# A change to a kernel

A Trainium2 kernel in raw Bass. Each change is traced through the code before it is run; then its result is given, and at the end why.

## The inputs

The reference program's inputs, by name, type and shape:

~~~text
x: float32 [12500, 48]
src: int32 [200000]
dst: int32 [200000]
edge_attr_32: float32 [200000, 32]
edge_attr_48: float32 [200000, 48]
L0_gnn_W1: float32 [128, 128]
L0_gnn_b1: float32 [128]
L0_gnn_W2: float32 [128, 48]
L0_gnn_b2: float32 [48]
L1_gnn_eps: float32 [1]
~~~

## The kernel

This version passes the check below. Parts that the changes do not touch are left out, as marked.

~~~python
from contextlib import ExitStack
import concourse.bass as bass
from concourse import mybir
F32 = mybir.dt.float32
F32R = mybir.dt.float32r
I32 = mybir.dt.int32
U32 = mybir.dt.uint32
ALU = mybir.AluOpType
ACT = mybir.ActivationFunctionType
AX = mybir.AxisListType
N = 12500
D = 48
DE = 32
H = 128
E = 200000
P = 128
TILES = 4
GE = P * TILES
UNROLL = 4
WIN = 48
GROUPS = -(-E // GE)
ITERS = -(-GROUPS // UNROLL)
LAST = GROUPS - 1 - (ITERS - 1) * UNROLL
SLOTS = ITERS * UNROLL
EPAD = SLOTS * GE
HALVES = SLOTS // 2
CHUNKS = 10
CN = N // CHUNKS
CB = 10
NP = CN // CB
PAIRS = SLOTS // 2
PARTS = 2
PICKS = 3
HB = CB // 2
PIECES = 2 * CHUNKS
EARLY = CHUNKS - 1
NORM_ITER = ITERS - 1 - 2 * EARLY
ACCW = P * ITERS
XROWS = N + 1
TROWS = -(-(XROWS + P) // P) * P
NORM_EPS = 1e-5
UNITS = [(m, c) for m in range(PICKS) for c in range(CHUNKS)]
SHARES = (UNITS[0:8], UNITS[8:15], UNITS[15:23], UNITS[23:30])
ROUND = 1.5 * 2 ** 23
assert CHUNKS * NP * CB == N and NP <= P and ACCW >= N and ITERS <= P and CB * D <= GE and WIN + D + DE == P
assert TROWS // P * D <= ACCW and UNROLL * GE + SLOTS * TILES <= PIECES * HB * D
def build(nc, x, xT, src_tiles, dst_tiles, dst_groups, e32, e48, w1, w2, b1, b2, eps, ident, iota, center, normed,
          src_rows, src_columns, places, earlier, spare, out):
    ctx = ExitStack()
    with ctx:
        def sb(name, shape, dt=F32):
            return ctx.enter_context(nc.sbuf_tensor(name, shape, dt))
        def pb(name, shape, dt=F32):
            return ctx.enter_context(nc.psum_tensor(name, shape, dt))
        def sem(name):
            return ctx.enter_context(nc.semaphore(name))
        def sems(name, n):
            return [sem(f"{name}{k}") for k in range(n)]
        x1_dram = nc.dram_tensor("x1_dram", (N, D), F32, kind="Internal").ap()
        table = [nc.dram_tensor(f"table{n}_dram", (TROWS, D), F32, kind="Internal").ap() for n in range(2)]
        ident_sb = sb("ident_sb", [P, P])
        iota_sb = sb("iota_sb", [P, WIN])
# ... lines 63 to 82 left out
        rel = sb("rel", [P, SLOTS, TILES])
        idx = sb("idx", [P, UNROLL, TILES], U32)
        edge = sb("edge", [P, UNROLL, TILES, P])
        e48_sb = sb("e48_sb", [P, UNROLL, TILES, D])
# ... lines 87 to 90 left out
        pre1 = sb("pre1", [P, 2, TILES, D])
        msg = sb("msg", [P, 2, TILES, D])
        places_sb = sb("places_sb", [NP, CHUNKS])
        at_place = sb("at_place", [NP, PICKS, CHUNKS, P], F32R)
        col_place = sb("col_place", [P, SLOTS + UNROLL])
        col_rest = sb("col_rest", [P, SLOTS])
        place_col = sb("place_col", [P, PICKS])
        picked = sb("picked", [P, D, CB])
# ... lines 99 to 102 left out
        staged = sb("staged", [D, CN])
# ... lines 104 to 116 left out
        earlier_sb = sb("earlier_sb", [P, P])
        spare_sb = sb("spare_sb", [P, 1])
        same = sb("same", [P, P])
        same_earlier = sb("same_earlier", [P, P])
        n_earlier = sb("n_earlier", [P, 1])
        to_spare = sb("to_spare", [P, 1])
        target = sb("target", [P, 1], U32)
        addend = sb("addend", [P, D])
        ps_t = [pb(f"ps_t{k}", [P, GE]) for k in range(2)]
        ps_h = [pb(f"ps_h{k}", [H, GE]) for k in range(2)]
        ps_awin = pb("ps_a", [P, H])
        ps_a = ps_awin[0:WIN, :]
        ps_m = pb("ps_m", [P, TILES, D])
        ps_s = pb("ps_s", [D, WIN])
        ps_nodes = pb("ps_nodes", [P, GE])
        ps_picked = [ps[:, 0:CB * D] for ps in (*ps_h, ps_t[0])]
        ps_place = [ps_t[1][0:NP, 0:P], ps_m[0:NP, :, :].rearrange("p t f -> p (t f)")[:, 0:P], ps_awin[0:NP, 0:P]]
        ps_row, ps_merged = ps_t[1][:, 0:P], ps_h[1][:, 0:D]
        s_dst_g = sem("s_dst_g")
        s_dst_t = sem("s_dst_t")
        s_ident = sem("s_ident")
        s_normed = sem("s_normed")
        s_const = sem("s_const")
        s_set = sem("s_set")
        s_table = sem("s_table")
        s_spread = sem("s_spread")
        s_wide = sem("s_wide")
        s_windows = sem("s_windows")
        s_n_wide = sem("s_n_wide")
        s_known = sem("s_known")
        s_prologue = sem("s_prologue")
        s_general = sem("s_general")
        s_passed = sem("s_passed")
        s_xT = sem("s_xT")
        s_x = sem("s_x")
        s_x1 = sem("s_x1")
        s_out = sem("s_out")
        N_CONST = 16
        def layer_sems(n):
            per_slot = {"idx": 2, "edges": 2, "window": UNROLL, "rows": UNROLL}
            counts = ("onehot", "awin", "stat", "trans", "edgeT", "pre", "h", "msgp", "sum", "msg", "seg", "acc",
                      "parts", "zeroed", "column", "row", "places", "ten", "picked", "staged", "nodes",
                      "resid", "square", "var", "std", "rstd", "norm")
            return {**{w: sems(f"s{n}_{w}", k) for w, k in per_slot.items()}, **{w: sem(f"s{n}_{w}") for w in counts}}
        def general_sems(n):
            counts = ("zeroed", "table", "idx", "edges", "dst", "rows", "trans", "edgeT", "pre", "h", "msgp", "sum",
                      "msg", "row", "same", "merged", "addend", "added", "step")
            return {w: sem(f"g{n}_{w}") for w in counts}
        S0, S1 = layer_sems(0), layer_sems(1)
        G0, G1 = general_sems(0), general_sems(1)
        block = ctx.enter_context(nc.Block())
        def wait_group(eng, s, i, u, back=0):
            if isinstance(i, int) and UNROLL * i + u - back < 0:
                return
            eng.wait_ge(s, i * UNROLL + (u - back + 1))
        def wait_count(eng, s, h, per, n):
            if isinstance(h, int) and per * h + n <= 0:
                return
            eng.wait_ge(s, h * per + n)
        def peeled(eng, body, count):
            body(0)
            with eng.Fori(1, count) as i:
                body(i)
        def layer(eng, body):
            body(0, None)
            with eng.Fori(1, NORM_ITER) as i:
                body(i, None)
            with eng.Fori(0, EARLY) as c:
                for h in range(2):
                    body(c * 2 + (NORM_ITER + h), (c, h))
            body(ITERS - 1, None)
        def number(piece, after=0):
            return piece[0] * 2 + (piece[1] + after)
        def gathered(S, u):
            return TILES - 1 if S is S1 and u < PICKS else TILES
        def groups_of(i):
            return range(LAST + 1 if last_iteration(i) else UNROLL)
        def first_iteration(i):
            return isinstance(i, int) and i == 0
        def last_iteration(i):
            return isinstance(i, int) and i == ITERS - 1
        def first_group(i, u):
            return first_iteration(i) and u == 0
        def last_group(i, u):
            return last_iteration(i) and u == LAST
        def by_width(eng, general, windowed):
            eng.wait_ge(s_known, 2)
            wide_groups = eng.value_load(n_wide_i[0:1, 0:1], min_val=0, max_val=SLOTS)
            with eng.If(wide_groups > 0):
                general()
            with eng.Else():
                windowed()
        FIRST_SPREAD = ((0, 0), (0, 1), (0, 2), (1, 0), (1, 1))
        def spread_in(i, u):
            return ((i + 1, 2), (i + 2, 0), (i + 2, 1))[u]
        def one(t, piece):
            return t[:, bass.ds(number(piece), 1)]
        def nodes_in_psum(piece):
            bank = ps_t[0] if isinstance(piece[0], int) and piece[1] else ps_nodes
            return bank[0:NP, 0:HB * D].unsqueeze(1)
        def chunks_of(nodes):
            return nodes.rearrange("p (c h) n -> p c (h n)", h=2)
        def by_chunk(sums):
            return sums[0:D, 0:N].rearrange("d (c n) -> d c n", c=CHUNKS)
        def by_node(dram):
            return dram.rearrange("(c p k) f -> p c (k f)", c=CHUNKS, p=NP)
        def store_chunk(sp, n, c):
            S, dram, nodes, done = ((S0, x1_dram, feats, s_x1), (S1, out, resid, s_out))[n]
            sp.wait_ge(S["norm"], number((c, 1), 1))
            sp.dma_start(by_node(dram)[:, bass.ds(c, 1)], chunks_of(nodes)[:, bass.ds(c, 1)]).then_inc(done, 16)
        @block.sync
        def _(sp):
            def load_idx(done, i, h, slot):
                sp.dma_start(idx[:, slot:slot + 2, :].rearrange("p g t -> p (g t)"),
                             src_tiles[:, bass.ds(i * (UNROLL * TILES) + h * 2 * TILES, 2 * TILES)]).then_inc(done, 16)
            def next_idx(S, gathered_in, i, h):
                for u in (2 * h, 2 * h + 1):
                    sp.wait_ge(S["rows"][u], gathered_in * (16 * gathered(S, u)) + 16 * gathered(S, u))
                load_idx(S["idx"][h], i, h, 2 * h)
            def load_e32(done, half, slot):
                sp.dma_start(edge[:, slot:slot + 2, :, 2 * D:P].rearrange("p g t f -> p (g t) f"),
                             e32[bass.ds(half, 1), :, :].rearrange("a p (t f) -> (a p) t f", f=DE)).then_inc(done, 16)
            def load_e48(done, half, slot):
                sp.dma_start(e48_sb[:, slot:slot + 2, :, :].rearrange("p g t f -> p (g t f)"),
                             e48[bass.ds(half, 1), :, :].rearrange("a p n -> (a p) n")).then_inc(done, 16)
            load_idx(S0["idx"][0], 0, 0, 0)
            sp.dma_start(dst_g, dst_groups).then_inc(s_dst_g, 16)
            load_idx(S0["idx"][1], 0, 1, 2)
            sp.dma_start(dst_t, dst_tiles).then_inc(s_dst_t, 16)
            def loads0(i, c):
                for u in groups_of(i):
# ... lines 248 to 253 left out
                    first = sp.value_load(base_row[0:1, bass.ds(i * UNROLL + u, 1)], min_val=0, max_val=N - WIN)
                    sp.dma_start(x_win[:, u, :], xT[:, bass.ds(first, WIN)]).then_inc(S0["window"][u], 16)
                if not last_iteration(i):
                    next_idx(S0, i, i + 1, 0)
                if c is not None:
                    store_chunk(sp, 0, c)
            def loads1(i, c):
                for h in range(2):
                    wait_group(sp, S1["sum"], i, 2 * h + 1, back=UNROLL)
                    load_e48(S1["edges"][h], i * 2 + h, 2 * h)
                    if h == 0 and not first_iteration(i):
                        next_idx(S1, i - 1, i, 1)
                if first_iteration(i):
                    store_chunk(sp, 0, EARLY)
                if not last_iteration(i):
                    next_idx(S1, i, i + 1, 0)
                if c is not None:
                    store_chunk(sp, 1, c)
            def loads_and_stores(loads):
                with sp.Fori(1, NORM_ITER + 2) as i:
                    loads(i, None)
                with sp.Fori(0, EARLY - 1) as c:
                    loads(c * 2 + (NORM_ITER + 2), c)
                    loads(c * 2 + (NORM_ITER + 3), None)
                loads(ITERS - 1, EARLY - 1)
            def windowed():
                loads0(0, None)
                loads_and_stores(loads0)
                sp.wait_ge(S0["trans"], GROUPS)
                load_idx(S1["idx"][0], 0, 0, 0)
                load_idx(S1["idx"][1], 0, 1, 2)
                loads1(0, None)
                loads_and_stores(loads1)
                store_chunk(sp, 1, EARLY)
                sp.wait_ge(s_x1, 16 * CHUNKS)
                sp.wait_ge(s_out, 16 * CHUNKS)
            def general_layer(G, n):
                def loads(h):
                    wait_count(sp, G["added"], h, 32 * TILES, 0)
                    sp.dma_start(idx[:, 0:2, :].rearrange("p g t -> p (g t)"),
                                 src_tiles[:, bass.ds(h * 2 * TILES, 2 * TILES)]).then_inc(G["idx"], 16)
                    (load_e48 if n else load_e32)(G["edges"], h, 0)
                sp.wait_ge(G["zeroed"], 1)
                sp.dma_start(table[n].rearrange("(p r) f -> p (r f)", p=P), zero_table).then_inc(G["table"], 16)
                peeled(sp, loads, HALVES)
                sp.wait_ge(G["added"], 16 * TILES * SLOTS)
                sp.wait_ge(G["table"], 16)
                sp.dma_start(chunks_of(resid), by_node(table[n][0:N, :])).then_inc(G["table"], 16)
            def general():
                for u in range(UNROLL):
                    sp.wait_ge(S0["rows"][u], 16 * TILES)
                sp.dma_start(chunks_of(feats), by_node(x[0:N, :])).then_inc(s_x, 16)
                general_layer(G0, 0)
                for c in range(CHUNKS):
                    store_chunk(sp, 0, c)
                sp.wait_ge(s_x1, 16 * CHUNKS)
                general_layer(G1, 1)
                for c in range(CHUNKS):
                    store_chunk(sp, 1, c)
                sp.wait_ge(s_out, 16 * CHUNKS)
            by_width(sp, general, windowed)
        @block.gpsimd
        def _(pool):
            def gather(cols, rows_of, index, done):
                pool.indirect_dma_start(out=cols, out_offset=None, in_=rows_of,
                                        in_offset=bass.IndirectOffsetOnAxis(ap=index, axis=0)).then_inc(done, 16)
            def gathers(S, rows_of, read, i):
                for u in groups_of(i):
                    pool.wait_ge(S["idx"][u // 2], i * 16 + 16)
                    wait_group(pool, S[read], i, u, back=UNROLL)
                    pool.sem_inc(s_passed, 1)
                    for t in range(gathered(S, u)):
                        gather(edge[:, u, t, D:2 * D], rows_of, idx[:, u, t:t + 1], S["rows"][u])
            gathers(S0, x, "trans", 0)
            def windowed():
                def others(S, rows_of, read):
                    with pool.Fori(1, ITERS - 1) as i:
                        gathers(S, rows_of, read, i)
                    gathers(S, rows_of, read, ITERS - 1)
                others(S0, x, "trans")
                pool.wait_ge(s_x1, 16 * CHUNKS)
                gathers(S1, x1_dram, "sum", 0)
                others(S1, x1_dram, "sum")
# ... lines 337 to 354 left out
            def general():
                for u in range(UNROLL):
                    pool.wait_ge(S0["rows"][u], 16 * TILES)
                general_layer(G0, 0)
                pool.wait_ge(s_x1, 16 * CHUNKS)
                general_layer(G1, 1)
            by_width(pool, general, windowed)
        @block.scalar
        def _(act):
            act.dma_start(ident_sb[:, :], ident).then_inc(s_ident, 16)
            act.dma_start(normed_sb[:, :], normed).then_inc(s_normed, 16)
            for dst, src in ((iota_sb[:, :], iota), (w1_dst[:, :], w1[0:D, :]), (w2_sb[:, :], w2), (b1_sb[:, :], b1),
                             (places_sb[:, :], places), (src_all, src_tiles),
                             (b2_sb[:, :], b2.to_broadcast([P, D])), (res_scale[:, :], eps.to_broadcast([P, 1])),
                             (center_sb[:, :], center), (w_full[:, :], w1), (earlier_sb[:, :], earlier),
                             (spare_sb[:, :], spare)):
                act.dma_start(dst, src).then_inc(s_const, 16)
            for u in range(UNROLL):
                act.dma_start(w_edge[D:P, u, :], w1[D:P, :]).then_inc(s_const, 16)
            act.dma_start(acc[0:D, 0:N], xT).then_inc(s_xT, 16)
            act.wait_ge(s_const, 16 * N_CONST)
            def squares(S, slot, centred):
                nc.scalar.activation(square[:, slot:slot + 1, :], centred, ACT.Square).then_inc(S["square"], 1)
            def deviations(S, c):
                act.wait_ge(S["var"], number(c, 1))
                nc.scalar.activation(one(std, c), one(var, c), ACT.Sqrt, bias=norm_eps[0:NP, :], scale=1.0 / D).then_inc(S["std"], 1)
            def squares_of_sums(n, S, c):
                act.wait_ge(S["resid" if n else "nodes"], number(c, 1))
                squares(S, c[1], one(resid, c) if n else nodes_in_psum(c))
            def norm_steps_after(n, S, i, c, u):
                if c is not None and c[1] == 0 and u == 0:
                    act.wait_ge(S["acc"], i * UNROLL)
                    nc.scalar.activation(staged[:, :].unsqueeze(1), by_chunk(acc)[:, bass.ds(c[0], 1), :],
                                         ACT.Copy).then_inc(S["staged"], 1)
            def steps0(i, c):
                for u in groups_of(i):
                    wait_group(act, S0["pre"], i, u, back=2)
                    wait_group(act, S0["trans"], i, u)
                    nc.scalar.activation(edgeT[:, u % 2, :], ps_t[u % 2][:, :], ACT.Copy).then_inc(S0["edgeT"], 1)
                    if c is not None and u == 2:
                        squares_of_sums(0, S0, c)
                    if c is not None and u == 3:
                        deviations(S0, c)
                    wait_group(act, S0["pre"], i, u, back=UNROLL)
                    wait_group(act, S0["awin"], i, u)
                    nc.scalar.activation(w_edge[0:WIN, u, :], ps_a[:, :], ACT.Copy).then_inc(S0["stat"], 1)
                    wait_group(act, S0["msgp"], i, u, back=2)
                    wait_group(act, S0["pre"], i, u)
                    nc.scalar.activation(hT[:, u % 2, :], ps_h[u % 2][:, :], ACT.Relu, bias=b1_sb[:, :]).then_inc(S0["h"], 1)
                    norm_steps_after(0, S0, i, c, u)
            def place_column(j, m):
                if not isinstance(j, int) or j >= 1:
                    act.wait_ge(S1["row"], j * PICKS + (m - PICKS + 1))
                nc.scalar.activation(place_col[:, m:m + 1], col_place[:, bass.ds(j * UNROLL + m, 1)], ACT.Copy).then_inc(S1["column"], 1)
            def steps1(i, c):
                for u in groups_of(i):
                    if u < PICKS and not last_iteration(i):
                        place_column(*spread_in(i, u))
                    if c is not None and u == 3:
                        squares_of_sums(1, S1, c)
                    wait_group(act, S1["seg"], i, u, back=2)
                    wait_group(act, S1["sum"], i, u)
                    nc.scalar.activation(msg[:, u % 2, :, :], pre1[:, u % 2, :, :], ACT.Relu).then_inc(S1["msg"], 1)
                    norm_steps_after(1, S1, i, c, u)
                    if c is not None and u == 3:
                        deviations(S1, c)
            def windowed():
                for n, S, steps in ((0, S0, steps0), (1, S1, steps1)):
                    layer(act, steps)
                    for h in range(2):
                        squares_of_sums(n, S, (EARLY, h))
                    for h in range(2):
                        deviations(S, (EARLY, h))
                    if n == 0:
                        for j, m in FIRST_SPREAD:
                            place_column(j, m)
            def norm(S):
                for m in range(PIECES + 1):
                    if m < PIECES:
                        if m >= 2:
                            act.wait_ge(S["var"], m - 1)
                        act.wait_ge(S["resid"], m + 1)
                        squares(S, m % 2, one(resid, divmod(m, 2)))
                    if m >= 1:
                        deviations(S, divmod(m - 1, 2))
            def general_steps0(h):
                for u in range(2):
                    wait_count(act, G0["trans"], h, 2, u + 1)
                    nc.scalar.activation(edgeT[:, 0, :], ps_t[0][:, :], ACT.Copy).then_inc(G0["edgeT"], 1)
                    wait_count(act, G0["pre"], h, 2, u + 1)
                    nc.scalar.activation(hT[:, 0, :], ps_h[0][:, :], ACT.Relu, bias=b1_sb[:, :]).then_inc(G0["h"], 1)
            def general_steps1(h):
                for u in range(2):
                    wait_count(act, G1["sum"], h, 2, u + 1)
                    nc.scalar.activation(msg[:, 0, :, :], pre1[:, 0, :, :], ACT.Relu).then_inc(G1["msg"], 1)
            def general():
                peeled(act, general_steps0, HALVES)
                norm(S0)
                peeled(act, general_steps1, HALVES)
                norm(S1)
            act.wait_ge(s_set, 1)
            nc.scalar.activation(root_eps[:, :], norm_eps[:, :], ACT.Sqrt).then_inc(s_table, 1)
            act.wait_ge(s_table, 1)
            by_width(act, general, windowed)
        @block.tensor
        def _(pe):
# ... lines 461 to 464 left out
            pe.wait_ge(s_wide, 1)
            nc.tensor.matmul(ps_t[1][:, 0:UNROLL], lhsT=ones[:, :], rhs=wide[:, :], start=True, stop=True).then_inc(s_n_wide, 1)
            pe.wait_ge(s_ident, 16)
            pe.wait_ge(s_const, 16 * N_CONST)
            def sum_messages(S, i, u, back):
                wait_group(pe, S["acc"], i, u, back=back + 1)
                wait_group(pe, S["msg"], i, u, back=back)
                v = (u - back) % UNROLL
                for t in range(TILES):
                    last = nc.tensor.matmul(ps_s[:, :], lhsT=msg[:, v % 2, t, :], rhs=edge[:, v, t, 0:WIN],
                                            start=(t == 0), stop=(t == TILES - 1))
                last.then_inc(S["seg"], 1)
            def output_layer(i, u, back):
                v = (u - back) % UNROLL
                wait_group(pe, S0["msg"], i, u, back=back + 1)
                wait_group(pe, S0["h"], i, u, back=back)
                for t in range(TILES):
                    last = nc.tensor.matmul(ps_m[:, t, :], lhsT=hT[:, v % 2, t * P:(t + 1) * P], rhs=w2_sb[:, :],
                                            start=True, stop=True)
                last.then_inc(S0["msgp"], 1)
            def steps0(i, c):
                for u in groups_of(i):
                    pe.wait_ge(S0["window"][u], i * 16 + 16)
                    wait_group(pe, S0["stat"], i, u, back=1)
                    pe.wait_ge(S0["edges"][u // 2], i * 16 + 16)
                    wait_group(pe, S0["onehot"], i, u)
                    wait_group(pe, S0["edgeT"], i, u, back=2)
                    pe.wait_ge(S0["rows"][u], i * (16 * TILES) + 16 * TILES)
                    for t in range(TILES):
                        last = nc.tensor.transpose(ps_t[u % 2][:, t * P:(t + 1) * P], edge[:, u, t, :], ident_sb[:, :])
                    last.then_inc(S0["trans"], 1)
                    nc.tensor.matmul(ps_a[:, :], lhsT=x_win[:, u, :], rhs=w1_dst[:, :], start=True, stop=True).then_inc(S0["awin"], 1)
                    if not first_group(i, u):
                        output_layer(i, u, 1)
                    wait_group(pe, S0["stat"], i, u)
                    wait_group(pe, S0["h"], i, u, back=2)
                    wait_group(pe, S0["edgeT"], i, u)
                    nc.tensor.matmul(ps_h[u % 2][:, :], lhsT=w_edge[:, u, :], rhs=edgeT[:, u % 2, :], start=True, stop=True).then_inc(S0["pre"], 1)
                    if not first_group(i, u):
                        sum_messages(S0, i, u, 1)
                    if c is not None and u == 1:
                        pe.wait_ge(S0["staged"], c[0] + 1)
                        to_nodes(S0, staged[:, :], c)
            def steps1(i, c):
                for u in groups_of(i):
                    wait_group(pe, S1["onehot"], i, u)
                    sum_messages(S1, i, u, 0)
                    if c is not None and u == 1:
                        pe.wait_ge(S1["staged"], c[0] + 1)
                        to_nodes(S1, staged[:, :], c)
                    if not last_iteration(i):
                        if u < PICKS:
                            place_row(*spread_in(i, u))
                        pick_rows(i + 1, SHARES[u])
            def place_row(j, m):
                if not isinstance(j, int) or j >= 1:
                    pe.wait_ge(S1["places"], j * PICKS + (m - PICKS + 1))
                pe.wait_ge(S1["column"], j * PICKS + (m + 1))
                nc.tensor.transpose(ps_place[m], place_col[:, m:m + 1].to_broadcast([P, NP]), ident_sb[:, :]).then_inc(S1["row"], 1)
            def pick_rows(j, units):
                for m, c in units:
                    if c == 0:
                        pe.wait_ge(S1["places"], j * PICKS + (m + 1))
                    for part in range(PARTS):
                        last = nc.tensor.matmul(ps_picked[m], lhsT=at_place[:, m, c, :], rhs=x1_parts[:, c, part, :],
                                                start=(c == 0 and part == 0), stop=(c == CHUNKS - 1 and part == PARTS - 1))
                    if c == CHUNKS - 1:
                        last.then_inc(S1["ten"], 1)
            def to_nodes(S, sums, c):
                for k in range(HB):
                    first = c[1] * HB + k
                    last = nc.tensor.matmul(nodes_in_psum(c)[:, 0, k * D:(k + 1) * D], lhsT=sums[:, first:first + (NP - 1) * CB + 1:CB],
                                            rhs=center_sb[:, :], start=True, stop=True)
                last.then_inc(S["nodes"], 1)
            def last_to_nodes(S):
                pe.wait_ge(S["acc"], GROUPS)
                for h in range(2):
                    to_nodes(S, acc[0:D, EARLY * CN:N], (EARLY, h))
            def windowed():
                layer(pe, steps0)
                output_layer(ITERS - 1, LAST + 1, 1)
                sum_messages(S0, ITERS - 1, LAST + 1, 1)
                last_to_nodes(S0)
                for m in range(PICKS):
                    place_row(0, m)
                pe.wait_ge(S0["parts"], PARTS * PIECES)
                pick_rows(0, UNITS[0:10])
                place_row(1, 0)
                pick_rows(0, UNITS[10:20])
                place_row(1, 1)
                pick_rows(0, UNITS[20:30])
                layer(pe, steps1)
                last_to_nodes(S1)
            def merge_tiles(G, h, u):
                for t in range(TILES):
                    n = u * TILES + t
                    wait_count(pe, G["dst"], h, 2, u + 1)
                    wait_count(pe, G["same"], h, 2 * TILES, n)
                    nc.tensor.transpose(ps_row, dst_f[:, t:t + 1].to_broadcast([P, P]), ident_sb[:, :]).then_inc(G["row"], 1)
                    wait_count(pe, G["addend"], h, 2 * TILES, n)
                    wait_count(pe, G["msg"], h, 2, u + 1)
                    wait_count(pe, G["same"], h, 2 * TILES, n + 1)
                    nc.tensor.matmul(ps_merged, lhsT=same[:, :], rhs=msg[:, 0, t, :], start=True, stop=True).then_inc(G["merged"], 1)
            def general_steps0(h):
                for u in range(2):
                    pe.wait_ge(G0["edges"], h * 16 + 16)
                    wait_count(pe, G0["rows"], h, 64 * TILES, (u + 1) * 32 * TILES)
                    for t in range(TILES):
                        last = nc.tensor.transpose(ps_t[0][:, t * P:(t + 1) * P], edge[:, u, t, :], ident_sb[:, :])
                    last.then_inc(G0["trans"], 1)
                    wait_count(pe, G0["edgeT"], h, 2, u + 1)
                    nc.tensor.matmul(ps_h[0][:, :], lhsT=w_full[:, :], rhs=edgeT[:, 0, :], start=True, stop=True).then_inc(G0["pre"], 1)
                    wait_count(pe, G0["h"], h, 2, u + 1)
                    for t in range(TILES):
# ... lines 579 to 581 left out
            def general_steps1(h):
                for u in range(2):
                    merge_tiles(G1, h, u)
            def general():
                pe.wait_ge(s_known, 2)
                peeled(pe, general_steps0, HALVES)
                peeled(pe, general_steps1, HALVES)
            by_width(pe, general, windowed)
        @block.vector
        def _(dve):
            def linked(s):
                count = [0]
                def link(ins):
                    count[0] += 1
                    ins.then_inc(s, 1)
                    dve.wait_ge(s, count[0])
                return link
# ... lines 599 to 608 left out
            nc.vector.tensor_tensor(spread[:, :, :], ident_sb[0:ITERS, 0:ITERS].unsqueeze(2).to_broadcast([ITERS, ITERS, UNROLL]),
                                    base[:, :].unsqueeze(1).to_broadcast([ITERS, ITERS, UNROLL]), ALU.mult).then_inc(s_spread, 1)
            dve.wait_ge(s_normed, 16)
            nc.vector.tensor_scalar(late[:, :], base[:, :], normed_sb[:, :], None, ALU.is_lt)
            link(nc.vector.tensor_reduce(high[:, :], by_group, AX.X, ALU.max))
            link(nc.vector.tensor_tensor(high[:, :], high[:, :], base[:, :], ALU.subtract))
            nc.vector.scalar_tensor_tensor(wide[:, :], high[:, :], float(WIN), late[:, :], ALU.is_ge, ALU.max).then_inc(s_wide, 1)
            dve.wait_ge(s_windows, 1)
            nc.vector.tensor_copy(base_row[:, :], ps_t[0][0:1, 0:SLOTS]).then_inc(s_known, 1)
            dve.wait_ge(s_n_wide, 1)
            link(nc.vector.tensor_reduce(n_wide[:, :], ps_t[1][0:1, 0:UNROLL], AX.X, ALU.add))
# ... lines 620 to 626 left out
            src_col = src_all.rearrange("p (g t) -> p g t", t=TILES)[:, :, TILES - 1]
            link(nc.vector.memset(col_place[:, :], 0.0))
            link(nc.vector.tensor_scalar(places, src_col, 1.0 / CB, 0.5 / CB - 0.5, ALU.mult, ALU.add))
            link(nc.vector.tensor_scalar(places, places, ROUND, None, ALU.add))
            link(nc.vector.tensor_scalar(col_rest[:, :], places, -ROUND, -float(CB), ALU.add, ALU.mult))
            link(nc.vector.tensor_tensor(col_rest[:, :], col_rest[:, :], src_col, ALU.add))
            def onehot(S, i, u, ahead=0):
                wait_group(dve, S["seg"], i, u, back=UNROLL - ahead)
                for t in range(TILES):
                    last = nc.vector.tensor_scalar(edge[:, (u + ahead) % UNROLL, t, 0:WIN], iota_sb[:, :],
                                                   rel[:, bass.ds(i * UNROLL + u + ahead, 1), t], None, ALU.is_equal)
                last.then_inc(S["onehot"], 1)
            def accumulate(S, i, u, back):
                first = dve.value_load(base_row[0:1, bass.ds(i * UNROLL + (u - back), 1)], min_val=0, max_val=N - WIN)
                wait_group(dve, S["acc"], i, u, back=back + 1)
                wait_group(dve, S["seg"], i, u, back=back)
                nc.vector.tensor_tensor(acc[0:D, bass.ds(first, WIN)], acc[0:D, bass.ds(first, WIN)], ps_s[:, :], ALU.add).then_inc(S["acc"], 1)
            def add_b2(done, slot):
                nc.vector.tensor_tensor(msg[:, slot, :, :], ps_m[:, :, :], b2_sb[:, :].unsqueeze(1).to_broadcast([P, TILES, D]),
                                        ALU.add).then_inc(done, 1)
            def offset_messages(i, u, back):
                wait_group(dve, S0["seg"], i, u, back=back + 2)
                wait_group(dve, S0["msgp"], i, u, back=back)
                add_b2(S0["msg"], (u - back) % 2)
            def zero_sums(read, c, pieces=1):
                dve.wait_ge(read, c * pieces + pieces)
                nc.vector.tensor_copy(by_chunk(acc)[:, bass.ds(c, 1), :], zeros[:, :].unsqueeze(1).to_broadcast([D, 1, CN])).then_inc(S0["zeroed"], 1)
            def steps0(i, c):
                for u in groups_of(i):
                    if c is not None and c[1] == 1 and u == 0:
                        zero_sums(S0["staged"], c[0])
                    if not last_group(i, u):
                        onehot(S0, i, u, ahead=1)
                    if not first_group(i, u):
                        offset_messages(i, u, 1)
                    norm_steps(S0, c, u, in_psum, feats)
                    if not first_group(i, u):
                        accumulate(S0, i, u, 1)
            def find_places(j, m):
                if not isinstance(j, int) or j >= 1:
                    dve.wait_ge(S1["ten"], j * PICKS + (m - PICKS + 1))
                dve.wait_ge(S1["row"], j * PICKS + (m + 1))
                nc.vector.tensor_tensor(at_place[:, m, :, :], ps_place[m].unsqueeze(1).to_broadcast([NP, CHUNKS, P]),
                                        places_sb[:, :].unsqueeze(2).to_broadcast([NP, CHUNKS, P]), ALU.is_equal).then_inc(S1["places"], 1)
            def select_rows(j, m):
                dve.wait_ge(S1["ten"], j * PICKS + (m + 1))
                if not isinstance(j, int) or j + m > 0:
                    dve.wait_ge(S1["picked"], j * (2 * PICKS) + 2 * m)
                nc.vector.scalar_tensor_tensor(picked[:, :, :].rearrange("p f k -> p k f"),
                                               iota_sb[:, 0:CB].unsqueeze(2).to_broadcast([P, CB, D]),
                                               col_rest[:, bass.ds(j * UNROLL + m, 1)], ps_picked[m].rearrange("p (k f) -> p k f", f=D),
                                               ALU.is_equal, ALU.mult).then_inc(S1["picked"], 1)
                dve.wait_ge(S1["picked"], j * (2 * PICKS) + (2 * m + 1))
                nc.vector.tensor_reduce(edge[:, m, TILES - 1, D:2 * D], picked[:, :, :], AX.X, ALU.add).then_inc(S1["picked"], 1)
            def steps1(i, c):
                for u in groups_of(i):
                    if not last_group(i, u):
                        onehot(S1, i, u, ahead=1)
                    if u == 0:
                        select_rows(i, 2)
                    elif not last_iteration(i):
                        if u >= 2:
                            select_rows(i + 1, u - 2)
                        find_places(*spread_in(i, u - 1))
                    if u < PICKS:
                        dve.wait_ge(S1["picked"], i * (2 * PICKS) + (2 * u + 2))
                    wait_group(dve, S1["msg"], i, u, back=2)
                    dve.wait_ge(S1["edges"][u // 2], i * 16 + 16)
                    dve.wait_ge(S1["rows"][u], i * (16 * gathered(S1, u)) + 16 * gathered(S1, u))
                    nc.vector.tensor_tensor(pre1[:, u % 2, :, :], edge[:, u, :, D:2 * D], e48_sb[:, u, :, :], ALU.add).then_inc(S1["sum"], 1)
                    if not first_group(i, u):
                        accumulate(S1, i, u, 1)
                    norm_steps(S1, c, u, in_resid, resid)
            def as_nodes(t):
                return t.rearrange("p c (k f) -> p (c k) f", f=D)
            def flat(t):
                return t.rearrange("p c k -> p (c k)")
            def over_features(t):
                return flat(t).unsqueeze(2).to_broadcast([NP, HB, D])
            def add_residual(S, c):
                dve.wait_ge(S["nodes"], number(c, 1))
                nc.vector.scalar_tensor_tensor(one(resid, c), one(feats, c), res_scale[0:NP, :], nodes_in_psum(c),
                                               ALU.mult, ALU.add).then_inc(S["resid"], 1)
            def sum_squares(S, c):
                dve.wait_ge(S["square"], number(c, 1))
                nc.vector.tensor_reduce(flat(one(var, c)), as_nodes(square[:, c[1]:c[1] + 1, :]), AX.X, ALU.add).then_inc(S["var"], 1)
            def divide(S, c, centred, nodes):
                dve.wait_ge(S["std"], number(c, 1))
                nc.vector.reciprocal(one(rstd, c), one(std, c)).then_inc(S["rstd"], 1)
                dve.wait_ge(S["rstd"], number(c, 1))
                nc.vector.tensor_tensor(as_nodes(one(nodes, c)), centred, over_features(one(rstd, c)), ALU.mult).then_inc(S["norm"], 1)
            def in_psum(c):
                return as_nodes(nodes_in_psum(c))
            def in_resid(c):
                return as_nodes(one(resid, c))
            def split(c):
                x1, done = one(feats, c), S0["parts"]
                part = [x1_parts[:, bass.ds(c[0], 1), a, c[1] * HB * D:(c[1] + 1) * HB * D] for a in range(PARTS)]
                dve.wait_ge(S0["norm"], number(c, 1))
                nc.vector.tensor_scalar(part[0], x1, 0.0, None, ALU.add).then_inc(done, 1)
                dve.wait_ge(done, number(c) * PARTS + 1)
                nc.vector.tensor_tensor(part[1], x1, part[0].bitcast(F32), ALU.subtract).then_inc(done, 1)
            def norm_steps(S, c, u, centred, nodes):
                if c is not None and u == 2 and S is S1:
                    add_residual(S, c)
                if c is not None and u == (2 if S is S0 else 3):
                    sum_squares(S, c)
                if c is not None and u == 3:
                    divide(S, c, centred(c), nodes)
                    if nodes is feats:
                        split(c)
            def windowed():
                onehot(S0, 0, 0)
                dve.wait_ge(s_xT, 16)
                layer(dve, steps0)
                offset_messages(ITERS - 1, LAST + 1, 1)
                accumulate(S0, ITERS - 1, LAST + 1, 1)
                onehot(S1, 0, 0)
                for h in range(2):
                    sum_squares(S0, (EARLY, h))
                for h in range(2):
                    divide(S0, (EARLY, h), in_psum((EARLY, h)), feats)
                find_places(0, 0)
                for h in range(2):
                    split((EARLY, h))
                find_places(0, 1)
                find_places(0, 2)
                zero_sums(S0["nodes"], EARLY, 2)
                for m in range(2):
                    select_rows(0, m)
                    find_places(1, m)
                dve.wait_ge(S0["zeroed"], CHUNKS)
                layer(dve, steps1)
                accumulate(S1, ITERS - 1, LAST + 1, 1)
                dve.wait_ge(S1["ten"], PICKS * ITERS)
                dve.wait_ge(S1["places"], PICKS * ITERS + 2)
                for h in range(2):
                    add_residual(S1, (EARLY, h))
                for h in range(2):
                    sum_squares(S1, (EARLY, h))
                for h in range(2):
                    divide(S1, (EARLY, h), in_resid((EARLY, h)), resid)
            def general_layer(G, S, n, link):
                per_half = [0]
                def steps(h):
                    count = [0]
                    def step(ins):
                        count[0] += 1
                        ins.then_inc(G["step"], 1)
                        wait_count(dve, G["step"], h, per_half[0], count[0])
                    for u in range(2):
                        dst_of = dst_t[:, bass.ds(h * (2 * TILES) + u * TILES, TILES)]
                        if n == 0:
                            step(nc.vector.tensor_scalar(dst_idx[:, :], dst_of, 0.0, None, ALU.add))
                        nc.vector.tensor_scalar(dst_f[:, :], dst_of, 0.0, None, ALU.add).then_inc(G["dst"], 1)
                        if n == 0:
                            wait_count(dve, G["msgp"], h, 2, u + 1)
                            add_b2(G["msg"], 0)
                        else:
                            dve.wait_ge(G["edges"], h * 16 + 16)
                            wait_count(dve, G["rows"], h, 32 * TILES, (u + 1) * 16 * TILES)
                            nc.vector.tensor_tensor(pre1[:, 0, :, :], edge[:, u, :, D:2 * D], e48_sb[:, u, :, :], ALU.add).then_inc(G["sum"], 1)
                        for t in range(TILES):
                            m = u * TILES + t
                            wait_count(dve, G["dst"], h, 2, u + 1)
                            wait_count(dve, G["row"], h, 2 * TILES, m + 1)
                            nc.vector.tensor_scalar(same[:, :], ps_row, dst_f[:, t:t + 1], None, ALU.is_equal).then_inc(G["same"], 1)
                            wait_count(dve, G["same"], h, 2 * TILES, m + 1)
                            step(nc.vector.tensor_tensor(same_earlier[:, :], same[:, :], earlier_sb[:, :], ALU.mult))
# ... lines 796 to 803 left out
                def center(c):
                    r, f, m = one(resid, c), one(feats, c), one(mean, c)
                    if n == 0:
                        link(nc.vector.tensor_tensor(r, r, f, ALU.add))
                    else:
                        link(nc.vector.scalar_tensor_tensor(r, f, res_scale[0:NP, :], r, ALU.mult, ALU.add))
                    link(nc.vector.tensor_reduce(flat(m), as_nodes(r), AX.X, ALU.add))
                    link(nc.vector.tensor_scalar(m, m, 1.0 / D, None, ALU.mult))
                    nc.vector.tensor_tensor(as_nodes(r), as_nodes(r), over_features(m), ALU.subtract).then_inc(S["resid"], 1)
# ... lines 813 to 822 left out
            def general():
                link = linked(s_general)
                dve.wait_ge(s_x, 16)
                dve.wait_ge(s_xT, 16)
                general_layer(G0, S0, 0, link)
                dve.wait_ge(s_x1, 16 * CHUNKS)
                general_layer(G1, S1, 1, link)
            by_width(dve, general, windowed)
def kernel(**inputs):
# ... lines 832 to 836 left out
    def padded_rows(a, rows, fill):
        out = np.full((rows,) + a.shape[1:], fill, a.dtype)
        out[:a.shape[0]] = a
        return out
    def by_halves(a):
        f = a.shape[1]
        a = padded_rows(a, EPAD, 0).reshape(HALVES, 2, P, TILES * f)
        return np.ascontiguousarray(a.transpose(0, 2, 1, 3)).reshape(HALVES, P, 2 * TILES * f)
    def by_tiles(a, fill):
        a = padded_rows(a, EPAD, fill).reshape(SLOTS, P, TILES)
        return np.ascontiguousarray(a.transpose(1, 0, 2)).reshape(P, SLOTS * TILES)
    picked_src = np.ascontiguousarray(by_tiles(src, 0).reshape(P, PAIRS, 2, TILES)[:, :, 1, TILES - 1])
    arrays = {
# ... lines 850 to 862 left out
        "iota": np.tile(np.arange(WIN, dtype=np.float32), (P, 1)),
# ... lines 864 to 872 left out
    args = [nc.dram_tensor(k, a.shape, mybir.dt.from_np(a.dtype), kind="ExternalInput").ap() for k, a in arrays.items()]
    out = nc.dram_tensor("out", (N, D), F32, kind="ExternalOutput").ap()
# ... lines 875 to 877 left out
~~~

## The check

Each version is built for the chip and then run in the instruction-level simulator with its race detector on. The run must end, and the outputs must be finite and agree with the reference within bounds. A version can fail by a data race, a semaphore race, a deadlock, NaN or inf, wrong values, a read of memory that it has not written, or a refusal by the build. The simulator fills memory that was never written with NaN and refuses most reads of bytes that still belong to an earlier tile.

## Change 1, to the kernel above

~~~diff
--- before.py
+++ after.py
@@ -126,11 +126,12 @@
         ps_h = [pb(f"ps_h{k}", [H, GE]) for k in range(2)]
         ps_awin = pb("ps_a", [P, H])
         ps_a = ps_awin[0:WIN, :]
+        ps_iota = ps_awin[:, 0:WIN]
         ps_m = pb("ps_m", [P, TILES, D])
         ps_s = pb("ps_s", [D, WIN])
         ps_nodes = pb("ps_nodes", [P, GE])
         ps_picked = [ps[:, 0:CB * D] for ps in (*ps_h, ps_t[0])]
-        ps_place = [ps_t[1][0:NP, 0:P], ps_m[0:NP, :, :].rearrange("p t f -> p (t f)")[:, 0:P], ps_awin[0:NP, 0:P]]
+        ps_place = [ps_t[1][0:NP, 0:P], ps_m[0:NP, :, :].rearrange("p t f -> p (t f)")[:, 0:P]]
         ps_row, ps_merged = ps_t[1][:, 0:P], ps_h[1][:, 0:D]
         s_dst_g = sem("s_dst_g")
         s_dst_t = sem("s_dst_t")
@@ -151,6 +152,7 @@
         s_x = sem("s_x")
         s_x1 = sem("s_x1")
         s_out = sem("s_out")
+        s_iota = sem("s_iota")
         N_CONST = 16
         def layer_sems(n):
             per_slot = {"idx": 2, "edges": 2, "window": UNROLL, "rows": UNROLL}
@@ -206,9 +208,6 @@
                 general()
             with eng.Else():
                 windowed()
-        FIRST_SPREAD = ((0, 0), (0, 1), (0, 2), (1, 0), (1, 1))
-        def spread_in(i, u):
-            return ((i + 1, 2), (i + 2, 0), (i + 2, 1))[u]
         def one(t, piece):
             return t[:, bass.ds(number(piece), 1)]
         def nodes_in_psum(piece):
@@ -408,8 +407,8 @@
                 nc.scalar.activation(place_col[:, m:m + 1], col_place[:, bass.ds(j * UNROLL + m, 1)], ACT.Copy).then_inc(S1["column"], 1)
             def steps1(i, c):
                 for u in groups_of(i):
-                    if u < PICKS and not last_iteration(i):
-                        place_column(*spread_in(i, u))
+                    if u > 0 and not last_iteration(i):
+                        place_column(i + 2, u - 1)
                     if c is not None and u == 3:
                         squares_of_sums(1, S1, c)
                     wait_group(act, S1["seg"], i, u, back=2)
@@ -421,13 +420,16 @@
             def windowed():
                 for n, S, steps in ((0, S0, steps0), (1, S1, steps1)):
                     layer(act, steps)
+                    if n == 0:
+                        nc.scalar.activation(ps_iota, iota_sb[:, :], ACT.Copy).then_inc(s_iota, 1)
                     for h in range(2):
                         squares_of_sums(n, S, (EARLY, h))
                     for h in range(2):
                         deviations(S, (EARLY, h))
                     if n == 0:
-                        for j, m in FIRST_SPREAD:
-                            place_column(j, m)
+                        for j in range(2):
+                            for m in range(PICKS):
+                                place_column(j, m)
             def norm(S):
                 for m in range(PIECES + 1):
                     if m < PIECES:
@@ -505,22 +507,25 @@
                     if c is not None and u == 1:
                         pe.wait_ge(S0["staged"], c[0] + 1)
                         to_nodes(S0, staged[:, :], c)
+            def sum_last_messages(i, u):
+                if not first_group(i, u):
+                    wait_group(pe, S1["onehot"], i, u, back=1)
+                    sum_messages(S1, i, u, 1)
             def steps1(i, c):
                 for u in groups_of(i):
-                    wait_group(pe, S1["onehot"], i, u)
-                    sum_messages(S1, i, u, 0)
+                    sum_last_messages(i, u)
+                    if not last_iteration(i):
+                        if u > 0:
+                            place_row(i + 2, u - 1)
+                        pick_rows(i + 1, SHARES[u])
                     if c is not None and u == 1:
                         pe.wait_ge(S1["staged"], c[0] + 1)
                         to_nodes(S1, staged[:, :], c)
-                    if not last_iteration(i):
-                        if u < PICKS:
-                            place_row(*spread_in(i, u))
-                        pick_rows(i + 1, SHARES[u])
             def place_row(j, m):
-                if not isinstance(j, int) or j >= 1:
-                    pe.wait_ge(S1["places"], j * PICKS + (m - PICKS + 1))
+                if not isinstance(j, int) or j * PICKS + m >= 2:
+                    pe.wait_ge(S1["places"], j * PICKS + (0, -1, 1)[m])
                 pe.wait_ge(S1["column"], j * PICKS + (m + 1))
-                nc.tensor.transpose(ps_place[m], place_col[:, m:m + 1].to_broadcast([P, NP]), ident_sb[:, :]).then_inc(S1["row"], 1)
+                nc.tensor.transpose(ps_place[m % 2], place_col[:, m:m + 1].to_broadcast([P, NP]), ident_sb[:, :]).then_inc(S1["row"], 1)
             def pick_rows(j, units):
                 for m, c in units:
                     if c == 0:
@@ -553,7 +558,9 @@
                 pick_rows(0, UNITS[10:20])
                 place_row(1, 1)
                 pick_rows(0, UNITS[20:30])
+                place_row(1, 2)
                 layer(pe, steps1)
+                sum_last_messages(ITERS - 1, LAST + 1)
                 last_to_nodes(S1)
             def merge_tiles(G, h, u):
                 for t in range(TILES):
@@ -636,6 +643,11 @@
                     last = nc.vector.tensor_scalar(edge[:, (u + ahead) % UNROLL, t, 0:WIN], iota_sb[:, :],
                                                    rel[:, bass.ds(i * UNROLL + u + ahead, 1), t], None, ALU.is_equal)
                 last.then_inc(S["onehot"], 1)
+            def onehots(i, u):
+                wait_group(dve, S1["seg"], i, u, back=UNROLL - 1)
+                nc.vector.tensor_tensor(edge[:, (u + 1) % UNROLL, :, 0:WIN], ps_iota.unsqueeze(1).to_broadcast([P, TILES, WIN]),
+                                        rel[:, bass.ds(i * UNROLL + (u + 1), 1), :].rearrange("p g t -> p (g t)").unsqueeze(2)
+                                        .to_broadcast([P, TILES, WIN]), ALU.is_equal).then_inc(S1["onehot"], 1)
             def accumulate(S, i, u, back):
                 first = dve.value_load(base_row[0:1, bass.ds(i * UNROLL + (u - back), 1)], min_val=0, max_val=N - WIN)
                 wait_group(dve, S["acc"], i, u, back=back + 1)
@@ -666,7 +678,7 @@
                 if not isinstance(j, int) or j >= 1:
                     dve.wait_ge(S1["ten"], j * PICKS + (m - PICKS + 1))
                 dve.wait_ge(S1["row"], j * PICKS + (m + 1))
-                nc.vector.tensor_tensor(at_place[:, m, :, :], ps_place[m].unsqueeze(1).to_broadcast([NP, CHUNKS, P]),
+                nc.vector.tensor_tensor(at_place[:, m, :, :], ps_place[m % 2].unsqueeze(1).to_broadcast([NP, CHUNKS, P]),
                                         places_sb[:, :].unsqueeze(2).to_broadcast([NP, CHUNKS, P]), ALU.is_equal).then_inc(S1["places"], 1)
             def select_rows(j, m):
                 dve.wait_ge(S1["ten"], j * PICKS + (m + 1))
@@ -678,24 +690,27 @@
                                                ALU.is_equal, ALU.mult).then_inc(S1["picked"], 1)
                 dve.wait_ge(S1["picked"], j * (2 * PICKS) + (2 * m + 1))
                 nc.vector.tensor_reduce(edge[:, m, TILES - 1, D:2 * D], picked[:, :, :], AX.X, ALU.add).then_inc(S1["picked"], 1)
+            def accumulate_late(i, u):
+                if not (first_iteration(i) and u < 2):
+                    accumulate(S1, i, u, 2)
             def steps1(i, c):
                 for u in groups_of(i):
-                    if not last_group(i, u):
-                        onehot(S1, i, u, ahead=1)
-                    if u == 0:
-                        select_rows(i, 2)
-                    elif not last_iteration(i):
-                        if u >= 2:
-                            select_rows(i + 1, u - 2)
-                        find_places(*spread_in(i, u - 1))
                     if u < PICKS:
                         dve.wait_ge(S1["picked"], i * (2 * PICKS) + (2 * u + 2))
                     wait_group(dve, S1["msg"], i, u, back=2)
                     dve.wait_ge(S1["edges"][u // 2], i * 16 + 16)
                     dve.wait_ge(S1["rows"][u], i * (16 * gathered(S1, u)) + 16 * gathered(S1, u))
                     nc.vector.tensor_tensor(pre1[:, u % 2, :, :], edge[:, u, :, D:2 * D], e48_sb[:, u, :, :], ALU.add).then_inc(S1["sum"], 1)
-                    if not first_group(i, u):
-                        accumulate(S1, i, u, 1)
+                    if not last_group(i, u):
+                        onehots(i, u)
+                    accumulate_late(i, u)
+                    if u == 0:
+                        select_rows(i, 2)
+                    if u == 0 and not last_iteration(i):
+                        find_places(i + 1, 2)
+                    if u >= 2 and not last_iteration(i):
+                        select_rows(i + 1, u - 2)
+                        find_places(i + 2, u - 2)
                     norm_steps(S1, c, u, in_resid, resid)
             def as_nodes(t):
                 return t.rearrange("p c (k f) -> p (c k) f", f=D)
@@ -741,7 +756,8 @@
                 layer(dve, steps0)
                 offset_messages(ITERS - 1, LAST + 1, 1)
                 accumulate(S0, ITERS - 1, LAST + 1, 1)
-                onehot(S1, 0, 0)
+                dve.wait_ge(s_iota, 1)
+                onehots(0, -1)
                 for h in range(2):
                     sum_squares(S0, (EARLY, h))
                 for h in range(2):
@@ -757,7 +773,8 @@
                     find_places(1, m)
                 dve.wait_ge(S0["zeroed"], CHUNKS)
                 layer(dve, steps1)
-                accumulate(S1, ITERS - 1, LAST + 1, 1)
+                for u in (LAST + 1, LAST + 2):
+                    accumulate_late(ITERS - 1, u)
                 dve.wait_ge(S1["ten"], PICKS * ITERS)
                 dve.wait_ge(S1["places"], PICKS * ITERS + 2)
                 for h in range(2):
~~~

### Trace

1. Hunks in diff order.
 - `ps_iota = ps_awin[:, 0:WIN]` is new. `ps_place` shrinks to two banks, `ps_t[1]` and `ps_m`.
 - Semaphore `s_iota` is new. `FIRST_SPREAD` and `spread_in` go.
 - ACT: `place_column(i + 2, u - 1)` for u = 1..3; `ps_iota` is written after layer 0; six prologue columns instead of five.
 - PE: `sum_last_messages` sums one group late; `place_row` follows it; `to_nodes` moves behind `pick_rows`; `place_row` has new wait values and bank `m % 2`; `place_row(1, 2)` and a tail sum are added.
 - DVE: `onehots` reads `ps_iota`; `find_places` uses bank `m % 2`; `accumulate_late` lags two groups; `steps1` is reordered; the tail has two accumulations.

2. Constants: GROUPS = 391, ITERS = 98, LAST = 2, NORM_ITER = 79, SLOTS = 392. The last group is 390. Write g = 4i + u. Semaphores total about 135 with `s_iota`, below the 256 on the core, of which some are reserved.

3. Is `ps_iota` written safely? The last use of `ps_awin` in layer 0 is ACT's own read for `S0["stat"]`, after `awin` reached 391. ACT then waited on `pre` 391, which PE issues only after `stat` 391. So the read had completed. No later instruction writes this bank, because `ps_place[2]` is gone. ACT may write fp32 to PSUM, and `iota_sb` is covered by `s_const`. DVE waits `s_iota` 1 before `onehots(0, -1)`, and ACT needs nothing from DVE beyond layer 0 to reach that write.

4. Are the operands of `onehots` legal? One input is in PSUM and one in SBUF, so the one-PSUM-tensor rule of the Trainium skill's PSUM page holds. Shapes are [128, 4, 48] on all three. The `rel` index runs from 0 (u = -1) to 390 (i = 97, u = 1), inside 392. The output columns 0:48 do not meet the gathered columns 48:96. Values equal those of the old loop over tiles.

5. Reuse of a one-hot slot: group g+1 takes the slot of group g-3. The wait is `seg >= 4i + (u - 3 + 1)` = g-2, so group g-3 is summed. The first calls return without a wait, but the DVE has then waited `S0["seg"]` 391 in its last layer 0 accumulation.

6. PE sum at step g handles g-1. It waits onehot >= g, acc >= g-1, msg >= g, with v = (u-1)%4. At u = 0 that is v = 3 and `msg` slot 1, which is right. DVE step g adds g-2 after seg >= g-1 and acc >= g-2. ACT at g waits seg >= g-1, which PE step g-1 gives.
 Circular? DVE step g needs PE through g-1. PE step g needs msg for g-1 and DVE's accumulation at step g. ACT at g needs DVE's `sum` g+1, issued at the head of step g. The chain goes down in g, so no cycle.

7. `place_row` waits. Bank 0 is shared by m = 0 and 2, bank 1 holds m = 1.
 - (j,0) follows reader (j-1,2), count 3j: offset 0.
 - (j,1) follows (j-1,1), count 3j-1: offset -1.
 - (j,2) follows (j,0), count 3j+1: offset 1.
 The exemption covers only (0,0) and (0,1); (0,2) waits places >= 1. All three match `(0, -1, 1)[m]`.

8. Prologue by hand. ACT makes columns (0,0), (0,1), (0,2), then (1,m) behind rows 1, 2, 3. PE makes rows 1, 2, then waits places 1 for row 3. DVE's `find_places(0, 0)` needs row 1 only, so it opens. The two splits bring `parts` to 40; places 2 and 3 follow. PE picks m = 0 (ten 1), row 4 with places >= 3, m = 1 (ten 2), row 5 with places >= 2, m = 2 (ten 3), row 6 with places >= 4. DVE gives places 4 after ten 1 and row 4, and places 5 after ten 2 and row 5. Everything advances.

9. Middle iteration. `SHARES` end m = 0, 1, 2 at PE steps (i,1), (i,2), (i,3).
 - DVE (i,0): `select_rows(i, 2)` and `find_places(i + 1, 2)` need ten(i,2) and row(i+1,2), both from PE (i-1,3).
 - PE (i,1): `place_row(i + 2, 0)` needs places 3i+6, from DVE (i,0).
 - DVE (i,2): select (i+1,0), find (i+2,0) need PE (i,1).
 - DVE (i,3): select (i+1,1), find (i+2,1) need PE (i,2).
 - PE (i,3): row (i+2,2) needs places 3i+7, from DVE (i,2).
 The places order stays (j,0), (j,1), (j,2). Could `pick_rows` overwrite `ps_picked[m]` before its reader? It waits for `find_places(i + 1, m)`, which follows `select_rows(i, m)`, whose PSUM read was waited on through `picked`. Closed. Columns of (i+2,m) wait for row (i+1,m), again an earlier iteration.

10. Picked rows before `pre1`: group (i,0) waits 6i+2 and (i,1) waits 6i+4, both from the preceding iteration or prologue. Group (i,2) waits 6i+6, from DVE (i,0). The edge slot's previous reader is finished, since each select stands behind an `msg` wait that implies that `sum`: slot 0 at (i,2) by msg 4i+1, slot 1 at (i,3) by msg 4i+2, slot 2 at (i,0) by msg 4i-1.

11. Norm steps with the longer lag. ACT (i,0) waits acc >= 4i. Group 4i-1 is added at DVE (i,1), which needs msg >= 4i and seg >= 4i, both available before that ACT wait. PE (i,1) then finds `staged`, and its column comes from ACT (i,1), after the copy. `ps_nodes` is next written at PE (i+1,1) behind acc >= 4i+4, a DVE step later than `add_residual` at (i,2). `staged` is rewritten only after acc 4i+8, hence after PE (i+1,1). ACT (i,3) waits `resid` from DVE (i,2), and DVE (i,3) issues its `sum` before waiting for `square` and `std`. No loop forms.

12. Tail. Onehot total is 1 + 390 = 391. `sum_last_messages(97, 3)` waits onehot 391, acc 390, msg 391. `accumulate_late(97, 3)` adds 389 with seg 390; (97,4) adds 390 with seg 391. PE waits acc 391 before `last_to_nodes`. Iteration 96 touches `col_place` index 394 < 396. The final places count is 296 = 3·98+2, as waited. The unused row (98,2) waits places 295, and that is reached. Parts of `general_layer`, `general_steps0`, `kernel`, `loads0` and `steps` are left out and are not judged; visible general code never names a removed item.

13. Every wait value agrees with its last reader, and the dependences always point backwards. The riskiest new access is the second use of `ps_t[1]` for m = 2, closed by `pe.wait_ge(S1["places"], j * PICKS + (0, -1, 1)[m])`. The `ps_iota` read is closed by `dve.wait_ge(s_iota, 1)`. The forecast is a pass.

Verdict before the run: it passes the check (chance of passing: 88 in 100).

### Result

The version passed the check. It also gave the right result on a Trainium2 chip.

## Why change 1 passed

A near version deadlocked:

~~~text
DeadlockException: Deadlock detected!
simulate(): machine quiescent with 33 timeline(s) still parked — deadlock:
  core 0 I-1483: parked on SemWait { wait: SyncWait { sync_type: semaphore, id: 117, ant_name: Some("s_x1"), wait_mode: sem_ge_imm, wait_value: Some(160), wait_reg: None }, receive_overhead_ns: 8 }
  core 0 I-2192: parked on SemWait { wait: SyncWait { sync_type: semaphore, id: 155, ant_name: Some("s0_var"), wait_mode: sem_ge_imm, wait_value: Some(19), wait_reg: None }, receive_overhead_ns: 8 }
[cut]
~~~

From that version to this one (the hunks that bear on the fault; 5 others are left out):

~~~diff
--- before.py
+++ after.py
@@ -424,4 +421,6 @@
                 for n, S, steps in ((0, S0, steps0), (1, S1, steps1)):
                     layer(act, steps)
+                    if n == 0:
+                        nc.scalar.activation(ps_iota, iota_sb[:, :], ACT.Copy).then_inc(s_iota, 1)
                     for h in range(2):
                         squares_of_sums(n, S, (EARLY, h))
@@ -429,8 +428,7 @@
                         deviations(S, (EARLY, h))
                     if n == 0:
-                        act.wait_ge(S0["stat"], GROUPS)
-                        nc.scalar.activation(ps_iota, iota_sb[:, :], ACT.Copy).then_inc(s_iota, 1)
-                        for j, m in FIRST_SPREAD:
-                            place_column(j, m)
+                        for j in range(2):
+                            for m in range(PICKS):
+                                place_column(j, m)
             def norm(S):
                 for m in range(PIECES + 1):
@@ -526,5 +524,5 @@
             def place_row(j, m):
                 if not isinstance(j, int) or j * PICKS + m >= 2:
-                    pe.wait_ge(S1["places"], j * PICKS + (m - (2 if m else 0)))
+                    pe.wait_ge(S1["places"], j * PICKS + (0, -1, 1)[m])
                 pe.wait_ge(S1["column"], j * PICKS + (m + 1))
                 nc.tensor.transpose(ps_place[m % 2], place_col[:, m:m + 1].to_broadcast([P, NP]), ident_sb[:, :]).then_inc(S1["row"], 1)
~~~

The easiest place to break was where `ps_iota` is written. DVE runs `dve.wait_ge(s_iota, 1)` and `onehots(0, -1)` before its layer-0 tail `sum_squares(S0, (EARLY, h))`. So ACT must write `ps_iota` before it needs anything from those sums.

In this version the Copy follows `layer(act, steps)` directly, ahead of `squares_of_sums` and `deviations`. ACT's last bank read is also finished there: it waited for `pre` 391, and PE issues that only after `stat` 391. The dropped `act.wait_ge(S0["stat"], GROUPS)` is therefore implied.

The near version put the Copy after `deviations`. That waits `number((9, 0), 1)` = 19 on `S["var"]`, the `s0_var` 19 in the message. DVE would raise it only after passing `s_iota`, which ACT had not yet raised: a cycle of two. The wait on `s_x1` for 160 is downstream, since chunk 9 needs `norm` 20. DVE's own parked line is cut, so its side is read from the code, and the rule is the code's own wait order.

The shared place banks are the second risk. `(0, -1, 1)[m]` makes each transpose wait for the bank's previous reader: 3j, 3j-1 and 3j+1. The near version's m = 2 wait was only 3j; what that does was not run past the deadlock.

The trace in hindsight. The forecast was right. Step 3 decided it: "ACT needs nothing from DVE beyond layer 0 to reach that write" is exactly the property that the near version lacked, though the trace did not set it against DVE's tail order. Steps 7 to 9 closed the bank reuse, and recounting gives the same values: 3i+6, 3i+7, 296 and 295. The result settles, for this run, that the two-group lag, the prologue order and the new tail end without deadlock or race, and that values hold on the chip too. Step 12 left the unprinted parts unjudged, and no step leaned on them.

To carry over. When one engine's new prologue value is consumed at the head of another engine's tail, check that the producer writes it before its first wait on anything that tail produces.
